# A change to a kernel

A Trainium2 kernel in raw Bass. Each change is traced through the code before it is run; then its result is given, and at the end why.

## The inputs

From the reference program:

~~~python
kernel_name = 'mk_gnn_resnorm_d1_gnn_r32_89f8e5'
_drawn_inputs = setup_inputs
def setup_inputs(seed: int=0):
    np.random.seed(seed)
    _w = jnp.asarray
    def _rec_inputs():
        import jax
        import jax.numpy as jnp
        _gk = jax.random.key(seed)
        x = -0.0002117 + 1 * jax.random.normal(jax.random.fold_in(_gk, 1), (10000, 512), jnp.float32)
        src = jax.random.randint(jax.random.fold_in(_gk, 2), (10000,), 0, 10000, jnp.int32)
        dst = jnp.minimum((10000 * jax.random.uniform(jax.random.fold_in(_gk, 3), (10000,)) ** 2.0).astype(jnp.int32), 9999)
        _o = jnp.argsort(dst, stable=True)
        src = src[_o]
        dst = dst[_o]
        return (x, src, dst)
    x, src, dst = _rec_inputs()
    def _L0_gnn_setup():
        import jax, jax.numpy as jnp
        import numpy as np
        from functools import partial
        N_NODES = 50000
        N_EDGES = 5000
        D = 512
        N_LAYERS = 8
        LN_EPS = 1e-05
        def _layer_norm(x, g, b):
            mu = jnp.mean(x, axis=-1, keepdims=True)
            var = jnp.mean(jnp.square(x - mu), axis=-1, keepdims=True)
            return (x - mu) * jax.lax.rsqrt(var + LN_EPS) * g + b
        key = jax.random.key(seed)
        ks = jax.random.split(key, 4)
        features = jax.random.normal(ks[0], (N_NODES, D), dtype=jnp.float32)
        src = jax.random.randint(ks[1], (N_EDGES,), 0, N_NODES, dtype=jnp.int64)
        dst = jax.random.randint(ks[2], (N_EDGES,), 0, N_NODES, dtype=jnp.int64)
        Ws = jax.random.normal(ks[3], (N_LAYERS, D, D), dtype=jnp.float32) * (1.0 / np.sqrt(D))
        bs = jnp.zeros((N_LAYERS, D), dtype=jnp.float32)
        ln_g = jnp.ones((N_LAYERS, D), dtype=jnp.float32)
        ln_b = jnp.zeros((N_LAYERS, D), dtype=jnp.float32)
        return {'features': features, 'src': src, 'dst': dst, 'Ws': Ws, 'bs': bs, 'ln_g': ln_g, 'ln_b': ln_b}
    _L0_gnn_all = _L0_gnn_setup()
    _L0_gnn_in = {k: v for k, v in _L0_gnn_all.items() if k in ('Ws', 'bs', 'ln_g', 'ln_b')}
    del _L0_gnn_all
    return {'x': x, 'src': src, 'dst': dst, 'L0_gnn_Ws': _L0_gnn_in['Ws'], 'L0_gnn_bs': _L0_gnn_in['bs'], 'L0_gnn_ln_g': _L0_gnn_in['ln_g'], 'L0_gnn_ln_b': _L0_gnn_in['ln_b']}
def setup_inputs(seed=0):
    import zlib
    import numpy as np
    out = dict(_drawn_inputs(seed))
    spreads = {'L0_gnn_bs': (0.0, 0.1), 'L0_gnn_ln_g': (1.0, 0.2), 'L0_gnn_ln_b': (0.0, 0.1)}
    factors = {}
    for name, (base, spread) in spreads.items():
        noise = np.random.default_rng([zlib.crc32(name.encode()), seed]).standard_normal(out[name].shape)
        drawn = base * np.exp(spread * noise) if base else spread * noise
        out[name] = jnp.asarray(drawn.astype(out[name].dtype))
    for name, factor in factors.items():
        out[name] = (out[name] * factor).astype(out[name].dtype)
    return out
~~~

## The kernel

This version passes the check below. Parts that the changes do not touch are left out, as marked.

~~~python
import concourse.bass as bass
from concourse import mybir
from contextlib import ExitStack
N = 10000
E = 10000
D = 512
LAYERS = 8
EPS = 1e-5
P = 128
KB = D // P
ET = P - 1
NE = 80
NR = 80
PADDED = NR * P
GS = 5
SC = 8
RUN = 32
RUNS = 3
CR = RUN * P
UN = 2 * GS
# ... lines 21 to 28 left out
ROWS = PADDED + 1024
NT = NE + UN
TRIO = 3
# ... lines 32 to 44 left out
LC = LAYERS - 1
FAC_STEPS = 8
KINDS = 5
# ... lines 48 to 62 left out
def build(nc, x, src, dst, dst_prev, dst_row, Ws, bs, ln_g, ln_b, out):
    hbufs = [nc.dram_tensor(f"h_rows{i}", (ROWS, D), f32).ap() for i in range(2)]
    rank_d = nc.dram_tensor("node_rows", (P, NR), i32).ap()
    coef_d = nc.dram_tensor("row_factors", (KINDS, LC, SLACK + RUNS * CR), f32).ap()
    vec_d = nc.dram_tensor("row_vectors", (LAYERS, 2 * KINDS, D), f32).ap()
    abc_d = nc.dram_tensor("variance_terms", (LC, 3), f32).ap()
    outs_d = nc.dram_tensor("out_degrees", (PADDED, COLS), f32).ap()
    ctx = ExitStack()
    with ctx:
        def sb(n, s, d=f32):
            return ctx.enter_context(nc.sbuf_tensor(n, s, d))
        def sem(n):
            return ctx.enter_context(nc.semaphore(n))
        agg_t = sb("agg_t", [P, KB, PADDED])
        with nc.sbuf_tensor("dst_low_digits", [P, (NE - HT) // G, P, G], bf16) as kept_digits:
            dst_lo_a = kept_digits
        w_all = sb("w_all", [P, 2, KB, D], f32r)
        w_hi, w_lo = w_all[:, 0, :, :], w_all[:, 1, :, :]
        w_raw = sb("w_raw", [P, 2, D])
        b_rows = sb("b_rows", [P, D], f32r)
        b_raw = w_raw
        with nc.sbuf_tensor("rows", [P, UN, D], f32) as gathered:
# ... lines 85 to 94 stand in the diff
        co_fac_t = sb("constant_factors", [P, TRIO, P], f32r)
        iota = sb("iota", [P, P])
        ones_w = sb("ones_w", [P, P], f32r)
        negm = sb("negm", [2, 1])
        idx = sb("idx", [P, 2, NT + UN], i32)
        idx_now, idx_h = idx[:, 0, :], idx[:, 1, :]
        idx_f = idx[:, 0, 0:NR]
        by_tile = sb("by_tile", [P, 2, NT + AHEAD])
        wgt, rel = by_tile[:, 0, :], by_tile[:, 1, :]
        q0 = sb("q0", [1, NT], i32)
        lay_t = sb("lay_t", [1, LAYERS], i32)
        at_t = sb("at_t", [1, 6], i32)
        slot = sb("slot", [P, UN + 2], i32)
        quads_t = slot[0:1, UN:UN + 2]
        small = sb("small", [P, 25])
        stats = small[:, 0:12].rearrange("p (a b) -> p a b", b=6)
        mv = small[:, 12:16].rearrange("p (a b) -> p a b", b=2)
        var, rstd, mhalf, zcol = small[:, 16:18], small[:, 18:20], small[:, 20:21], small[:, 21:25]
        ps_g = ctx.enter_context(nc.psum_tensor("ps_a", [P, GS, KB, P], f32))
        ps_a = [ps_g[:, i, :, :] for i in range(GS)]
        ps_y = [ctx.enter_context(nc.psum_tensor(f"ps_y{i}", [P, D], f32)) for i in range(2)]
        ps_z = ctx.enter_context(nc.psum_tensor("ps_z", [P, D], f32))
        ps_l = [ps_g[:, 2 * i:2 * i + 2, :, :].rearrange("p a k n -> p (a k n)") for i in range(2)]
# ... lines 118 to 124 stand in the diff
        def view(flat, shape, d):
            if d is not f32:
                flat = flat.bitcast(d)
            if len(shape) == 3:
                flat = flat.rearrange("p (a b) -> p a b", b=shape[2])
            if len(shape) == 4:
                flat = flat.rearrange("p (a b c) -> p a b c", b=shape[2], c=shape[3])
            if len(shape) == 5:
                flat = flat.rearrange("p (a b c d) -> p a b c d", b=shape[2], c=shape[3], d=shape[4])
            return flat
        def words(shape, d):
            size = 1
            for n in shape[1:]:
                size *= n
            return size * (2 if d is bf16 else 4) // 4
        def part(shape, d=f32):
            n = words(shape, d)
            flat = agg_t[:, :, :].rearrange("p k n -> p (k n)")[0:shape[0], Space.at:Space.at + n]
            Space.at += n
            return view(flat, shape, d)
        def lent(home, at, shape, d=f32):
            return view(home[0:shape[0], at:at + words(shape, d)], shape, d)
        w_raw_f = w_raw[:, :, :].rearrange("p a n -> p (a n)")
        rows_f = rows[:, :, :].rearrange("p a n -> p (a n)")
# ... lines 149 to 153 left out
        ramp = lent(w_raw_f, 0, [P, P, G], bf16)
        zero_row = part([P, D])
# ... lines 156 to 165 left out
        ones_r = lent(rows_f, 0, [P, NC * P])
        outs, ins = part([NR, P]), part([NR, P])
        outs_c = lent(rows_f, NC * P, [NR, P, COLS])
        w_ring = [rows[:, 6 + n, :] for n in range(4)]
# ... lines 170 to 173 left out
        only, mixed, plain = part([NR, P]), part([NR, P]), part([NR, P])
# ... lines 175 to 178 left out
        before = part([NR, NC])
# ... lines 180 to 184 left out
        dtab = lent(rows_f, NC * P + P * COLS, [P, NE, COLS])
# ... lines 186 to 191 left out
        is_new, into, order = part([P, NE]), part([P, NE]), part([P, NE])
        cut = part([P, 2])
# ... lines 194 to 199 left out
        p_b, p_g, p_z = [part([LC, D]) for _ in range(3)]
        Space.at = spot
        Space.at = spot - 2 * words([P, 2, CE], bf16)
        v_hi = part([LC, 3, D], f32r)
        Space.at = spot
        v_lo = lent(rows_f, NC * P, [LC, 3, D], f32r)
        c_cols = part([P, KB, LC * 9])
        b_stats, b_mv, b_var, b_rstd = part([LC, 6]), part([LC, 2]), part([LC, 1]), part([LC, 1])
        u_stats, u_mv = part([LC, 3, 6]), part([LC, 3, 2])
        abc = part([LC, 3])
# ... lines 210 to 217 left out
        over = Space.at
# ... lines 219 to 221 left out
        after, Space.at = Space.at, spot
        src_hi_t = part([NR, NE * P], bf16)
        src_lo_t = part([P, NE * P], bf16)
        spot = Space.at = max(after, Space.at)
        dst_hi_t = part([NR, NE * P], bf16)
        dst_lo_t = part([P, NE * P], bf16)
        after, Space.at = Space.at, spot
        put_hi, put_lo = part([P, 2 * CT // G, NR, G], bf16), part([P, 2 * CT // G, P, G], bf16)
        put_v = part([P, 2 * CT // G, 7, NR, G], bf16)
        assert Space.at <= after
        assert after <= KB * PADDED, after
        Space.at = spot
        sum_p, sum_n = part([P, 2, P, G], bf16), part([P, 2, RUNS * RUN, G], bf16)
        sum_v = part([P, 2, 3, RUNS * RUN, G], bf16)
        assert Space.at <= after
        Space.at = over
        cls, scans = part([NR, NC, P]), part([NR, NC, P])
# ... lines 239 to 245 stand in the diff
        col_sum, col_scan, pos = [part([P, NC, NE]) for _ in range(3)]
        l_v, l_g, l_p = part([LC, 3, D]), part([LC, D]), part([LC, D])
        l_u, l_b = l_v[:, 0, :], l_v[:, 1, :]
        assert Space.at <= over + words([P, NE, NR + P], bf16), (Space.at, over)
        def dst_low(pack):
            return (dst_lo_a, pack) if pack < (NE - HT) // G else (dst_lo_z, pack - (NE - HT) // G)
        GX = 4
        Space.at = (GX - 1) * PADDED + (NR // GX - 1) * D
        f_stats, f_mean = part([P, FS, 6]), part([P, 2 * FS, 2])
        f_var, f_rstd, f_shift = part([P, 2 * FS]), part([P, 2 * FS]), part([P, 2 * FS])
        assert GX == KB and Space.at <= KB * PADDED
        def final_rows(t, n):
            at = t // GX * D
            return agg_t[0:n, t % GX, at:at + D]
        prm_in = sem("parameters_in")
        bst_ok = sem("bias_stats_made")
        z_ok = sem("constant_rows_normalised")
# ... lines 263 to 276 left out
        q_step = sem("pool_count_steps")
        ends_ok = sem("edge_ends_made")
        lay_ok = sem("layer_counts_made")
        q0_ok = sem("first_columns_made")
        rank_ok = sem("node_rows_made")
        rank_st = sem("node_rows_stored")
        rank_in = sem("node_rows_in")
        w0_in = sem("first_weights_in")
        ss_hot = sem("sum_one_hots_made")
        ss_sel = sem("sum_weights_made")
        ss_mm = sem("sums_added")
        ss_done = sem("constant_sums_made")
        vari_ok = sem("row_variances_made")
        sqrt_ok = sem("row_roots_made")
        fac_ok = sem("row_factors_made")
        fac_step = sem("row_factor_steps")
        fh_ok = sem("row_factors_high_made")
        fl_ok = sem("row_factors_low_made")
# ... lines 295 to 300 stand in the diff
        co_h = sem("constant_gelu_done")
        co_st = [sem(f"constant_rows_stored{k}") for k in range(TRIO)]
        co_tick = sem("constant_ticks")
        hot_ok = sem("one_hots_made")
        hist_ok = sem("histograms_done")
        turn_ok = sem("one_hots_turned")
        turned = sem("turned_one_hots_kept")
        val_ok = sem("lookup_values_ready")
        lk_ok = sem("lookup_rows_out")
        lk_ev = sem("lookup_rows_copied")
        mk_ok = sem("lookup_rows_masked")
        rd_ok = sem("lookup_rows_summed")
        fl_ev = sem("lookup_sums_kept")
        sc_in = sem("flagged_one_hots_made")
        sc_ok = sem("flagged_chunk_added")
        sums_ok = sem("row_sums_made")
        pre_ok = sem("prefix_done")
# ... lines 318 to 334 left out
        h_clear = sem("h_cleared")
        prev_in = sem("dst_prev_in")
        tick = sem("pool_ticks")
        g_in = [sem(f"rows_gathered{k}") for k in range(UN)]
# ... lines 339 to 383 left out
        def layer_counts(eng, L, earlier=None):
            word = eng.value_load(lay_t[0:1, L:L + 1], min_val=0, max_val=(1 << 21) - 1)
            pairs = within(word & 255, 0, NR // 2 - PAIRS_MIN) + PAIRS_MIN
            its = within((word >> 8) & 255, 0, NE // UN - ITS_MIN) + ITS_MIN
            trios = within(word >> 16, 0, N // (TRIO * P) + 1 - TRIOS_MIN) + TRIOS_MIN if L > 0 else 0
# ... lines 389 to 391 left out
        def place(eng, n, most):
            return eng.value_load(at_t[0:1, n:n + 1], min_val=SLACK if n in (2, 3) else 0, max_val=most)
        def tile_at(first, group, size):
            return within(first + group * size, 0, NT - size)
        def column(eng, t, first_row):
            row = eng.value_load(q0[0:1, bass.ds(t, 1)], min_val=SLACK, max_val=ROWS)
            return within(row - first_row, 0, PADDED - P)
        def trio_row(rb, g):
            return within(rb - (g + 1) * (TRIO * P), 0, SLACK + PADDED - TRIO * P)
        def both(factors):
            return factors.bitcast(f32r).unsqueeze(0).to_broadcast([2, KINDS, TRIO * P])
# ... lines 403 to 412 left out
        def _(sp):
# ... lines 414 to 417 left out
            for tile, table in ((p_b, bs), (p_g, ln_g), (p_z, ln_b)):
                sp.dma_start(tile, table[0:LC, :]).then_inc(prm_in, 16)
# ... lines 420 to 423 left out
            for n in range(2):
                sp.dma_start(coef_d[n * 3:n * 3 + 2, :, 0:SLACK].rearrange("a l (b n) -> (a l) b n", b=2),
                             b_rows[32:32 + 2 * LC, 0:SLACK // 2].bitcast(f32).unsqueeze(1).to_broadcast([2 * LC, 2, SLACK // 2]))\
                  .then_inc(fill_st, 16)
            sp.dma_start(coef_d[2, :, :].rearrange("l (p n) -> p l n", n=P),
                         ones_w[0:(SLACK + RUNS * CR) // P, :].bitcast(f32).unsqueeze(1).to_broadcast([(SLACK + RUNS * CR) // P, LC, P]))\
              .then_inc(fill_st, 16)
            def clear(h):
                sp.dma_start(h.rearrange("(a p) n -> p a n", p=P),
                             zero_row.unsqueeze(1).to_broadcast([P, ROWS // P, D])).then_inc(h_clear, 16)
# ... lines 434 to 439 left out
            for n in range(4, KB * LC):
# ... lines 441 to 444 left out
            sp.wait_ge(u_mm, KB * LC)
# ... lines 446 to 449 left out
            for n in (0, 3):
                kinds = min(3, KINDS - n)
                sp.dma_start(vec_d[1:LAYERS, n:n + kinds, :], v_hi[:, 0:kinds, :].bitcast(f32)).then_inc(vec_st, 16)
            sp.wait_ge(vl_ok, 1)
            for n in (0, 3):
                kinds = min(3, KINDS - n)
                sp.dma_start(vec_d[1:LAYERS, KINDS + n:KINDS + n + kinds, :], v_lo[:, 0:kinds, :].bitcast(f32)).then_inc(vec_st, 16)
            sp.wait_ge(us_ok, 2)
            sp.dma_start(abc_d, abc).then_inc(ab_st, 16)
            sp.wait_ge(ab_st, 16)
            sp.dma_start(abc_b, abc_d.partition_broadcast(P)).then_inc(ab_in, 16)
            sp.wait_ge(lay_ok, 1)
            chunks = place(sp, 5, RUNS)
            sp.sem_inc(fac_st, 16)
            with sp.Fori(0, chunks) as c:
                for n, made_ok, halves in ((0, fh_ok, fac_hi), (3, fl_ok, fac_lo)):
                    sp.wait_ge(made_ok, c * 2 + 2)
                    sp.sem_inc(sp_tick, 1)
                    sp.dma_start(coef_d[n:n + 2, :, bass.ds(c * CR + SLACK, CR)].rearrange("k l (p n) -> p (k l) n", n=RUN),
# ... lines 469 to 474 stand in the diff
            sp.wait_ge(lay_ok, 1)
            sp.wait_ge(q0_ok, 1)
            rb = place(sp, 3, ROWS)
            qb = place(sp, 2, ROWS)
            def weights(L, q):
                sp.wait_ge(w_ok, done(L * KB + q - 1))
                if q == 0:
                    sp.wait_ge(b_ok, done(L))
                sp.dma_start(w_raw[:, q % 2, :], Ws[L, q * P:(q + 1) * P, :]).then_inc(raw_in[q % 2], 16)
            counts = layer_counts(sp, 0)
            for L in range(LAYERS):
                pairs, its, _, pb, ib, _ = counts
                base = pb * 2
                first_row = rb if L > 0 else qb
                if L > 0:
                    for q in range(2, KB):
                        weights(L, q)
                    sp.wait_ge(w_ok, done(L * KB + KB - 1))
                    sp.dma_start(b_raw[0:2, 0, :], bs[L, :].partition_broadcast(2)).then_inc(b_in, 16)
                sp.wait_ge(agg_ok, done(ib * UN + its * UN))
                sp.sem_inc(sp_tick, 1)
                sp.dma_start(gam, ln_g[L, :].partition_broadcast(P)).then_inc(gb_in, 16)
                sp.dma_start(bet, ln_b[L, :].partition_broadcast(P)).then_inc(gb_in, 16)
                if L + 1 < LAYERS:
                    counts = layer_counts(sp, L + 1, counts)
                if L + 1 < LAYERS:
                    for q in range(2):
                        weights(L + 1, q)
                    with sp.Fori(0, pairs) as pair:
                        c = pair * 2
                        for k in range(2):
# ... lines 506 to 508 left out
                            sp.dma_start(hbufs[L % 2][bass.ds(within(first_row + (c + k) * P, 0, ROWS - P), P), :], made[k])\
# ... lines 510 to 513 left out
            def load(q):
                sp.dma_start(agg_t[:, :, bass.ds(q * D, D)],
                             x[bass.ds(q * D, D), :].rearrange("(k p) n -> p k n", p=P)).then_inc(x_in, 16)
# ... lines 517 to 526 left out
            at = (QUADS - 1) * D
            for k in range(FULL % GX):
                sp.dma_start(agg_t[:, k, at:at + D], x[at + k * P:at + k * P + P, :]).then_inc(x_in, 16)
# ... lines 530 to 535 left out
        def _(pool):
# ... lines 537 to 563 left out
            def link(ins):
                steps[0] += 1
                ins.then_inc(q_step, 1)
                pool.wait_ge(q_step, steps[0])
# ... lines 568 to 570 left out
            link(g.tensor_tensor(b_rstd, b_var, mhalf[0:LC, :], ALU.pow))
# ... lines 572 to 605 left out
            scaled(at_f[:, 4:5], at_f[:, 1:2], (SC - 1) / 2, SC)
# ... lines 607 to 626 left out
            for n, size, extra in ((0, 2 * P, 1), (1, UN * ET, 0), (2, TRIO * P, 0)):
# ... lines 628 to 642 left out
            link(g.tensor_scalar(quad_f[:, 0:1], quad_f[:, 0:1], float(QUADS - 2), None, ALU.min))
            link(g.tensor_copy(quads_t, quad_f))
            g.engine_nop().then_inc(lay_ok, 1)
            pool.wait_ge(w0_in, 16 * KB)
            for n in range(KB):
                pool.wait_ge(wh_ok, n + 1)
                g.tensor_tensor(w_lo[:, n, :], w_ring[n], w_hi[:, n, :].bitcast(f32), ALU.subtract).then_inc(w_ok, 1)
            pool.wait_ge(vh_ok, 1)
            pool.wait_ge(deg_ok, 1)
            g.tensor_tensor(v_lo, l_v, v_hi.bitcast(f32), ALU.subtract).then_inc(vl_ok, 1)
            pool.wait_ge(vec_st, 64)
            pool.wait_ge(w_ok, done(KB))
            def turn(L, table, ib, group, landed=None):
                i = ib * UN + group * UN
                for k in range(UN):
                    if k % GS == 0:
                        pool.wait_ge(ix_ok, ib * 2 + group * 2 + (L * 2 + k // GS + 1))
# ... lines 660 to 667 stand in the diff
                     .then_inc(g_in[k], 16)
            def load_factors(L, n):
                own = coef_d[:, L - 1, bass.ds(trio_row(rb, n), TRIO * P)]
                g.dma_start(co_fac.rearrange("r a n -> r (a n)"), both(own)).then_inc(co_in, 16)
            def sum_stage(L, table, its, ib, pb, constants):
                landed = None
                if L > 0:
                    with pool.Fori(1, constants[0]) as n:
                        pool.wait_ge(co_pe, (constants[1] + n) * TRIO)
                        pool.sem_inc(tick, 1)
                        load_factors(L, n)
                    stored(pb * 2)
                    landed = constants[0] + constants[1]
                with pool.Fori(0, its) as group:
                    turn(L, table, ib, group, landed)
            def low(j, c, k):
                pool.wait_ge(hi_ok, done(j + 1))
                pool.sem_inc(tick, 1)
                g.tensor_tensor(s_lo[:, k, :, :], agg_t[:, :, bass.ds(c * P, P)], s_hi[:, k, :, :].bitcast(f32),
                                ALU.subtract).then_inc(lo_ok, 1)
            def inverse(j, k):
                pool.wait_ge(mv_ok, done(j + 1))
                pool.sem_inc(tick, 1)
# ... lines 691 to 699 left out
                    for k in range(2):
                        low(base + c + k + 2, c + k + 2, k)
                        inverse(base + c + k, k)
                inverse(base + nb - 2, 0)
                inverse(base + nb - 1, 1)
            def stored(n):
                for k in range(2):
                    pool.wait_ge(h_st[k], 16 + n * 8)
                    pool.sem_inc(tick, 1)
            counts, rb = layer_counts(pool, 0), place(pool, 3, ROWS)
            for L in range(LAYERS):
                pairs, its, trios, pb, ib, cb = counts
                sum_stage(L, hbufs[(L - 1) % 2] if L > 0 else x, its, ib, pb, (trios, cb))
                if L + 1 < LAYERS:
                    counts = layer_counts(pool, L + 1, counts)
                if L + 1 < LAYERS:
                    pool.wait_ge(agg_ok, done(ib * UN + its * UN))
# ... lines 717 to 722 stand in the diff
            g.engine_nop().then_inc(lo_ok, 2)
            stored(pb * 2 + pairs * 2)
            pool.wait_ge(rank_in, 16)
            def gather(t, n):
                if t >= FS:
                    pool.wait_ge(f_sum, t - FS + 1)
                g.indirect_dma_start(out=rows[0:n, t % FS, :], out_offset=None, in_=hbufs[(LAYERS - 1) % 2][:, :],
                                     in_offset=bass.IndirectOffsetOnAxis(ap=idx_f[0:n, t:t + 1], axis=0))\
                 .then_inc(hf_in[t % FS], 16)
            for t, n in TILES[0:FS]:
                gather(t, n)
            for q, (first, last) in enumerate(GROUPS):
                for t, n in TILES[first + FS:last + FS]:
                    gather(t, n)
                own = places(q)
                pool.wait_ge(f_ve, q + 1)
                g.tensor_tensor(f_rstd[:, own], f_var[:, own], mhalf[:, :].to_broadcast([P, own.stop - own.start]),
                                ALU.pow).then_inc(f_rs, 1)
        @block.vector
        def _(dve):
# ... lines 743 to 746 left out
            def link(ins):
                steps[0] += 1
                ins.then_inc(v_step, 1)
                dve.wait_ge(v_step, steps[0])
# ... lines 751 to 1029 left out
                link(v.tensor_copy(pieces[:, 2 + n, :], look[:, KEPT[LEVELS + 2 + n], :]))
            for c in range(CH):
                k = c % 2
                if c >= 2:
                    dve.wait_ge(put_ok, c - 1)
                own = slice(c * CT, c * CT + CT)
                packs = slice(k * CT // G, (k + 1) * CT // G)
                for hot, n, digits in ((put_lo, 1, P), (put_hi, 0, NR)):
                    form = [P, CT // G, digits, G]
                    v.tensor_tensor(hot[:, packs, :, :], ramp[:, 0:digits, :].unsqueeze(1).to_broadcast(form),
                                    packed(spot_b[:, n, own]).unsqueeze(2).to_broadcast(form), ALU.is_equal)\
                     .then_inc(v_step, 1)
                steps[0] += 2
                dve.wait_ge(v_step, steps[0])
                for h in range(CT // G):
                    form = [P, 7, NR, G]
                    mine = slice(c * CT + h * G, c * CT + h * G + G)
                    v.tensor_tensor(put_v[:, packs.start + h, :, :, :],
# ... lines 1048 to 1053 stand in the diff
            v.tensor_copy(new_b, new_i).then_inc(news_ok, 1)
            link(v.tensor_copy(got_w.rearrange(flat), ps_f[1][:, 0:3 * NE]))
            link(v.tensor_copy(pieces[:, 4:7, :], got_w))
            link(v.tensor_scalar(got_i[:, 1, :], got_i[:, 1, :], 1, None, ALU.logical_shift_right))
            dve.wait_ge(rank_st, 16)
            for index, n in ((idx_now, 0), (idx_h, 2)):
                link(v.scalar_tensor_tensor(index[:, 0:NE], got_i[:, n, :], float(P), got_i[:, n + 1, :],
                                            ALU.mult, ALU.add))
            def select(i, k):
                return v.tensor_scalar(sel[:, k % GS, :], iota[:, :], rel[:, bass.ds(i, 1)], wgt[:, bass.ds(i, 1)],
                                       ALU.is_equal, ALU.mult)
# ... lines 1065 to 1074 stand in the diff
            link(v.tensor_tensor(wgt[:, 0:NE], got_w[:, 0, :], got_w[:, 2, :], ALU.add))
            dve.wait_ge(rel_ok, 1)
            link(v.tensor_copy(rel[:, 0:NE], ps_f[2][:, 0:NE]))
            link(v.tensor_copy(sum_q[:, 0:NE], ps_f[3][:, 0:NE]))
            link(v.tensor_tensor_scan(scan_q, ones[:, 0:NT], sum_q, 0.0, ALU.mult, ALU.add))
            link(v.tensor_tensor(scan_q, scan_q, sum_q, ALU.subtract))
            link(v.tensor_scalar(past_q, iota[:, 0:NT], cut[:, 0:1], float(SLACK), ALU.is_ge, ALU.add))
            link(v.tensor_tensor(q0[:, :], scan_q[0:1, :], past_q[0:1, :], ALU.add))
            v.tensor_copy(at_t[0:1, 2:3], q0[0:1, bass.ds(first_tile, 1)]).then_inc(q0_ok, 1)
            dve.wait_ge(q0_ok, 1)
            qb = place(dve, 2, ROWS)
            link(v.scalar_tensor_tensor(target, past_q[:, 0:NE], float(-SLACK), scan_q[:, 0:NE], ALU.add, ALU.add))
            link(v.tensor_tensor(got_i[:, 0, :], target, rel[:, 0:NE], ALU.add))
            link(v.tensor_scalar(got_i[:, 1, :], got_i[:, 0, :], 5, P - 1, ALU.logical_shift_right, ALU.bitwise_and))
            link(v.tensor_copy(spot_b[:, 0, :], got_i[:, 1, :]))
# ... lines 1090 to 1096 stand in the diff
                    dve.wait_ge(ss_mm, done(group * 2 + (h - 1)))
                    dve.sem_inc(dve_tick, 1)
                    for hot, n, digits in ((sum_p, 0, P), (sum_n, 1, RUNS * RUN)):
                        form = [P, digits, G]
                        v.tensor_tensor(hot[:, h, :, :], ramp[:, 0:digits, :],
                                        spot_b[:, n, own].unsqueeze(1).to_broadcast(form), ALU.is_equal).then_inc(ss_hot, 1)
                    dve.wait_ge(ss_hot, group * 4 + (h * 2 + 2))
                    form = [P, 3, RUNS * RUN, G]
                    v.tensor_tensor(sum_v[:, h, :, :, :], sum_n[:, h, :, :].unsqueeze(1).to_broadcast(form),
                                    pieces[:, 4:7, own].unsqueeze(2).to_broadcast(form), ALU.mult).then_inc(ss_sel, 1)
            dve.wait_ge(ss_done, 1)
            cols = RUNS * RUN
            link(v.tensor_copy(row_s, ps_f[0][:, 0:cols]))
            for n in range(1, 3):
# ... lines 1111 to 1117 stand in the diff
                made_steps = [0]
                def step(ins):
                    made_steps[0] += 1
                    ins.then_inc(fac_step, 1)
                    dve.wait_ge(fac_step, c * FAC_STEPS + made_steps[0])
                each = row_s[:, bass.ds(c * RUN, RUN)].unsqueeze(1).to_broadcast(form)
                dve.wait_ge(fac_st, c * 32 + 16)
                dve.sem_inc(dve_tick, 1)
                step(v.tensor_tensor(vari, each, term(0), ALU.mult))
                step(v.tensor_tensor(vari, vari, term(1), ALU.add))
                step(v.tensor_tensor(vari, vari, each, ALU.mult))
                step(v.tensor_tensor(vari, vari, term(2), ALU.add))
                v.tensor_scalar(vari, vari, EPS, None, ALU.max).then_inc(vari_ok, 1)
                dve.wait_ge(sqrt_ok, c + 1)
                step(v.reciprocal(root, root))
                step(v.tensor_tensor(work, root, root, ALU.mult))
                step(v.tensor_tensor(work, work, vari, ALU.mult))
# ... lines 1135 to 1139 left out
                for n, factor in ((1, root), (0, vari)):
                    dve.wait_ge(fh_ok, c * 2 + (2 - n))
                    dve.sem_inc(dve_tick, 1)
                    v.tensor_tensor(fac_lo[:, n, :, :], factor, fac_hi[:, n, :, :].bitcast(f32), ALU.subtract).then_inc(fl_ok, 1)
                assert made_steps[0] == FAC_STEPS
            def first_tiles(L):
                for half in range(2):
                    if L > 0:
                        indices(L, first_mixed + half * GS, half)
                tile = first_mixed if L > 0 else first_tile
                for k in range(AHEAD - 1):
                    select(tile + k, k).then_inc(sel_ok, 1)
            def zero_tail(at):
                v.tensor_copy(agg_t[:, :, bass.ds(at * P, 2 * P)],
                              zcol[:, :].unsqueeze(2).to_broadcast([P, KB, 2 * P])).then_inc(v_tail, 1)
            def sum_stage(L, its, pb, ib, nb, constants):
# ... lines 1156 to 1159 left out
                v.memset(agg_t[:, :, 0:1], 0.0).then_inc(zero_ok, 1)
                if L == 0:
# ... lines 1162 to 1164 left out
                    v.tensor_copy(agg_t[:, :, bass.ds(within(rb - qb, 0, PADDED - 1), 1)], zcol[:, :].unsqueeze(2)).then_inc(zero_ok, 1)
                tile, first_row = (first_mixed, rb) if L > 0 else (first_tile, qb)
                def tiles():
                    with dve.Fori(0, its) as group:
                        t = tile_at(tile, group, UN)
                        i = ib * UN + group * UN
                        for k in range(UN):
# ... lines 1172 to 1176 left out
                            col = agg_t[:, :, bass.ds(r0, 1)]
                            v.tensor_tensor(col, ps_a[k % GS][:, :, 0:1], col, ALU.add).then_inc(edge_ok, 1)
                            if k % GS == GS - 1:
                                indices(L, t + k // GS * GS + UN, k // GS)
# ... lines 1181 to 1197 left out
                if L > 0:
# ... lines 1199 to 1202 left out
                    dve.wait_ge(co_pe, (cb + trios) * TRIO)
                    dve.sem_inc(dve_tick, 1)
                select(tile + AHEAD - 1, AHEAD - 1).then_inc(sel_ok, 1)
                if L > 0:
                    dve.wait_ge(co_h, done((cb + trios) * TRIO))
                    dve.sem_inc(dve_tick, 1)
                tiles()
                if L + 1 < LAYERS:
                    dve.wait_ge(ix_ok, ib * 2 + its * 2 + (L * 2 + 2))
                    dve.wait_ge(sel_ok, ib * UN + its * UN + (L + 1) * AHEAD)
                    dve.sem_inc(dve_tick, 1)
                    first_tiles(L + 1)
            def centre(j, k):
# ... lines 1216 to 1223 left out
                v.scalar_tensor_tensor(ps_t[k], ps_y[k][:, :], mv[:, k, 0:1], gam,
                                       ALU.subtract, ALU.mult).then_inc(t_ok, 1)
            def scale(j, k):
                dve.wait_ge(t_ok, done(j + 1))
                dve.sem_inc(dve_tick, 1)
                dve.wait_ge(rs_ok, done(j + 1))
                v.scalar_tensor_tensor(ps_t[k], ps_t[k], rstd[:, k:k + 1], bet,
                                       ALU.mult, ALU.add).then_inc(u_ok, 1)
            def w_stage(L, pairs, pb):
                base, nb = pb * 2, pairs * 2
                dve.wait_ge(gb_in, (L + 1) * 32)
                dve.sem_inc(dve_tick, 1)
                centre(base, 0)
                with dve.Fori(0, pairs - 1) as pair:
                    j = base + pair * 2
                    for k in range(2):
                        centre(j + k + 1, 1 - k)
                        scale(j + k, k)
                scale(base + nb - 2, 0)
                centre(base + nb - 1, 1)
# ... lines 1244 to 1252 stand in the diff
                if L + 1 < LAYERS:
                    counts = layer_counts(dve, L + 1, counts)
                w_stage(L, pairs, pb)
            def add(t, n):
                dve.wait_ge(hf_in[t % FS], 16 * (t // FS + 1))
                own = final_rows(t, n)
                v.tensor_tensor(own, own, rows[0:n, t % FS, :], ALU.add).then_inc(f_sum, 1)
            def spread(t, n):
                dve.wait_ge(f_sum, t + 1)
                v.bn_stats(f_stats[0:n, t % FS, :], final_rows(t, n)).then_inc(f_st, 1)
            def mean(t, n):
                dve.wait_ge(f_st, t + 1)
                v.bn_aggr(f_mean[0:n, t % (2 * FS), :], f_stats[0:n, t % FS, :]).then_inc(f_mv, 1)
            def shift(q):
                own = places(q)
                dve.wait_ge(f_rs, q + 1)
                v.scalar_tensor_tensor(f_shift[:, own], f_mean[:, own, 0], -1.0, f_rstd[:, own],
# ... lines 1270 to 1285 left out
        def _(act):
# ... lines 1287 to 1289 left out
            for k in range(TRIO):
                act.sem_inc(co_st[k], 16)
# ... lines 1292 to 1306 left out
            def turn(m):
# ... lines 1308 to 1310 left out
                a.activation(table[:, m // 2 * D:m // 2 * D + D], ps_z[0:rows_n, :], ACT.Copy).then_inc(sturned, 1)
# ... lines 1312 to 1315 left out
            a.activation(c_cols.rearrange("p k (l n) -> p k l n", n=9)[:, :, :, 0],
                         ps_z[:, 0:KB * LC].rearrange("p (k l) -> p k l", l=LC), ACT.Copy).then_inc(cz_ok, 1)
            for q in range((LEVELS + 1) * CH, LOOKUPS * CH):
                if q == (LEVELS + 2) * CH:
                    act.wait_ge(u_mm, KB * LC)
                    act.wait_ge(lb_in, 48)
                    a.activation(l_u, ps_z[0:LC, :], ACT.Copy).then_inc(u_ev, 1)
# ... lines 1323 to 1334 left out
            act.wait_ge(lay_ok, 1)
            act.wait_ge(q0_ok, 1)
            chunks = place(act, 5, RUNS)
            with act.Fori(0, chunks) as c:
                act.wait_ge(vari_ok, c + 1)
                act.sem_inc(act_tick, 1)
                act.wait_ge(fac_st, c * 32 + 16)
                act.sem_inc(act_tick, 1)
                a.activation(root, vari, ACT.Sqrt).then_inc(sqrt_ok, 1)
                for n, factor in ((1, root), (0, vari)):
                    act.wait_ge(fac_ok, c * 2 + (2 - n))
                    act.sem_inc(act_tick, 1)
                    a.activation(fac_hi[:, n, :, :], factor, ACT.Copy).then_inc(fh_ok, 1)
# ... lines 1348 to 1351 left out
            first_tile, first_mixed = place(act, 0, NE), place(act, 1, NE)
            qb, rb = place(act, 2, ROWS), place(act, 3, ROWS)
            def constant_trio(L, n, g):
                row = trio_row(rb, g)
                def store(k):
                    hold(co_h, done(n * TRIO + k + 1))
                    act.dma_start(hbufs[L % 2][bass.ds(row + k * P, P), :], co_out[:, k, :]).then_inc(co_st[k], 16)
                for k in range(TRIO):
                    hold(co_pe, n * TRIO + k + 1)
                    hold(co_st[k], n * 16 + 16)
                    a.activation(co_out[:, k, :], ps_co[k], ACT.Gelu).then_inc(co_h, 1)
                    if k > 0:
                        store(k - 1)
                store(TRIO - 1)
# ... lines 1366 to 1368 left out
            def sum_stage(L, its, pb, ib):
# ... lines 1370 to 1372 left out
                tile, first_row = (first_mixed, rb) if L > 0 else (first_tile, qb)
                with act.Fori(0, its) as group:
                    t = tile_at(tile, group, UN)
                    for k in range(UN):
                        i = ib * UN + group * UN
# ... lines 1378 to 1380 left out
                        a.activation(agg_t[:, :, bass.ds(r0 + 1, P - 1)], ps_a[k % GS][:, :, 1:P], ACT.Copy)\
                         .then_inc(ev_ok, 1)
            def high(j, c, k):
                hold(y_ok, done(j - 1))
                a.activation(s_hi[:, k, :, :], agg_t[:, :, bass.ds(c * P, P)], ACT.Copy).then_inc(hi_ok, 1)
# ... lines 1386 to 1392 left out
            def w_stage(L, pairs, its, pb, ib):
# ... lines 1394 to 1396 left out
                hold(ev_ok, done(ib * UN + its * UN))
                hold(edge_ok, done(ib * UN + its * UN))
                for n in range(3):
                    high(base + n, n, n % 2)
                with act.Fori(0, pairs - 2) as pair:
                    c = pair * 2
                    for k in range(2):
                        j = base + c
                        high(j + k + 3, c + k + 3, 1 - k)
                        gelu(j + k, j, k, L + 1 == LAYERS, bass.ds(within(rb + (c + k) * P, 0, ROWS - P), P))
                high(base + nb - 1, nb - 1, 1)
                for n in range(4, 0, -1):
                    gelu(base + nb - n, base + nb - n - n % 2, n % 2, L + 1 == LAYERS,
                         bass.ds(within(rb + (nb - n) * P, 0, ROWS - P), P))
# ... lines 1411 to 1435 left out
        def _(pe):
# ... lines 1437 to 1475 left out
            def look_up(q):
# ... lines 1477 to 1489 left out
                for h in range(2):
                    m = mm(ps_l[q % 2][:, h * D:h * D + D], values,
                           high[:, c * CE + h * D:c * CE + h * D + D], start=True, stop=True)
# ... lines 1493 to 1509 left out
            def turn_constants():
                pe.wait_ge(c_ok, 1)
                pe.wait_ge(sturned, 4 * CH)
                for k in range(KB):
                    m = nc.tensor.transpose(ps_z[:, k * LC:k * LC + LC], p_b[:, k * P:k * P + P],
                                            ident_f[0:LC, 0:LC])
                m.then_inc(ct_ok, 1)
            def multiply(n):
# ... lines 1518 to 1521 left out
                mm(ps_z[0:LC, :], c_cols[:, n % KB, at:at + LC], w_ring[n % 4], start=n == 0,
                   stop=n == KB * LC - 1).then_inc(u_mm, 1)
# ... lines 1524 to 1566 left out
                pe.wait_ge(keep_ok, 1)
                pe.wait_ge(rank_ok, 1)
                pe.wait_ge(u_ev, 1)
                places(0)
            for lev in range(LEVELS):
                lookup(lev)
            lookup(REAL, turn_constants)
            lookup(LEVELS + 1)
            lookup(LEVELS + 2, first_places)
            lookup(LEVELS + 3)
            for c in range(CH):
                k = c % 2
                for j in range(CT):
                    t, pack = c * CT + j, (k * CT + j) // G
                    if j % G == 0:
                        pe.wait_ge(put_in, t // G + 1)
                    mm(ps_f[0][:, 0:4 * NE].rearrange("p (a b) -> p a b", b=NE), put_lo[:, pack, :, j % G],
                       put_v[:, pack, 0:4, :, j % G], start=t == 0, stop=t == NE - 1)
# ... lines 1585 to 1595 stand in the diff
            mm(sums, ident_b, nothing, start=True, stop=False)
            with pe.Fori(0, groups) as group:
                for h in range(2):
                    pe.wait_ge(ss_sel, group * 2 + (h + 1))
                    pe.sem_inc(pe_tick, 1)
                    for j in range(G):
                        m = mm(sums.rearrange("p (a b) -> p a b", a=3), sum_p[:, h, :, j], sum_v[:, h, :, :, j],
                               start=False, stop=False)
                    m.then_inc(ss_mm, 1)
            mm(sums, ident_b, nothing, start=False, stop=True).then_inc(ss_done, 1)
            def constant_stage(L, pb, trios, cb):
                pe.wait_ge(t_ok, done(pb * 2))
                pe.sem_inc(pe_tick, 1)
                with pe.Fori(0, trios) as g:
                    pe.wait_ge(co_in, (cb + g) * 16 + (L + 1) * 16)
                    pe.sem_inc(pe_tick, 1)
                    for k in range(TRIO):
                        pe.wait_ge(co_h, done((cb + g) * TRIO - TRIO + k + 1))
                        pe.sem_inc(pe_tick, 1)
                        mm(ps_co[k], co_fac[:, k, :], co_vec, start=True, stop=True).then_inc(co_pe, 1)
            def sum_stage(L, its, ib):
                with pe.Fori(0, its) as group:
                    for k in range(UN):
                        i = ib * UN + group * UN
# ... lines 1620 to 1623 left out
                        for b in range(KB):
                            m = mm(ps_a[k % GS][:, b, :], rows[:, k, b * P:(b + 1) * P], sel[:, k % GS, :],
                                   start=True, stop=True)
                        m.then_inc(agg_ok, 1)
            def bridge(L, pb):
# ... lines 1629 to 1632 left out
                for _ in range(BRIDGE):
# ... lines 1634 to 1667 left out
def kernel(x, src, dst, L0_gnn_Ws, L0_gnn_bs, L0_gnn_ln_g, L0_gnn_ln_b):
# ... lines 1669 to 1685 left out
    args.append(nc.dram_tensor("out_0", (N, D), f32, kind="ExternalOutput").ap())
    build(nc, *args)
    return run(nc, [arrays], core_ids=[0]).results[0]["out_0"]
~~~

## The check

Each version is built for the chip and then run in the instruction-level simulator with its race detector on. The run must end, and the outputs must be finite and agree with the reference within bounds. A version can fail by a data race, a semaphore race, a deadlock, NaN or inf, wrong values, a read of memory that it has not written, or a refusal by the build. The simulator fills memory that was never written with NaN and refuses most reads of bytes that still belong to an earlier tile.

## Change 1, to the kernel above

~~~diff
--- before.py
+++ after.py
@@ -85,10 +85,11 @@
             rows = gathered
         s_hi = sb("s_hi", [P, 2, KB, P], f32r)
         s_lo = sb("s_lo", [P, 2, KB, P], f32r)
-        sb("rows_rest", [P, UN - 5, D])
+        sb("rows_made", [P, 2, D])
         co_vec_t = sb("constant_vectors", [P, D], f32r)
+        sb("rows_rest", [P, UN - 7, D])
         made = [rows[:, 4, :], rows[:, 5, :]]
-        gam, bet = rows[:, 6, :], rows[:, 7, :]
+        gam, bet = rows[:, 8, :], rows[:, 9, :]
         with nc.sbuf_tensor("sel", [P, GS, P], f32) as selections:
             sel = selections
         sb("sel_first", [P, GS - TRIO, P])
@@ -118,7 +119,7 @@
         ps_f = [ps_g[:, i, :, :].rearrange("p k n -> p (k n)") for i in range(GS)]
         ps_r = [ps_f[4][:, 0:CT], ps_y[0][:, 0:CT]]
         ps_co = [ps_y[0][:, :], ps_y[1][:, :], ps_f[3]]
-        co_out, co_vec, co_fac = rows[:, 6:9, :], co_vec_t[0:2 * KINDS, :], co_fac_t[0:2 * KINDS, :, :]
+        co_out, co_vec, co_fac = rows[:, 7:10, :], co_vec_t[0:2 * KINDS, :], co_fac_t[0:2 * KINDS, :, :]
         ps_t = [ps_z[:, :], ps_f[4]]
         class Space:
             at = 0
@@ -239,7 +240,7 @@
         spot, Space.at = Space.at, over
         row_s, abc_b = part([P, RUNS * RUN]), part([P, LC, 3])
         vari, root, work = [part([P, LC, RUN]) for _ in range(3)]
-        fac_hi, fac_lo = [part([P, 2, LC, RUN], f32r) for _ in range(2)]
+        fac_hi, fac_lo = [lent(w_raw_f, n * 2 * LC * RUN, [P, 2, LC, RUN], f32r) for n in range(2)]
         assert Space.at <= spot
         Space.at = spot
         keep = part([P, NC, NE], bf16)
@@ -295,6 +296,7 @@
         vh_ok = sem("row_vectors_high_made")
         vl_ok = sem("row_vectors_low_made")
         fac_st = sem("row_factors_stored")
+        fac_all = sem("row_factors_landed")
         fill_st = sem("row_factors_filled")
         co_in = sem("constant_factors_in")
         co_pe = sem("constant_products_done")
@@ -469,6 +471,7 @@
                                  halves.bitcast(f32).rearrange("p k l n -> p (k l) n")).then_inc(fac_st, 16)
             sp.wait_ge(fac_st, chunks * 32 + 16)
             sp.sem_inc(sp_tick, 1)
+            sp.sem_inc(fac_all, 1)
             sp.wait_ge(fill_st, 48)
             sp.wait_ge(vec_st, 64)
             sp.wait_ge(h_clear, 32)
@@ -660,8 +663,11 @@
                         pool.sem_inc(tick, 1)
                         pool.wait_ge(agg_ok, done(i + k - GS))
                         pool.sem_inc(tick, 1)
-                    if 6 <= k < 6 + TRIO and L > 0:
-                        pool.wait_ge(co_st[k - 6], landed * 16 + 16)
+                    if k == 6 and L > 0:
+                        pool.wait_ge(co_pe, landed * TRIO)
+                        pool.sem_inc(tick, 1)
+                    if k > 6 and L > 0:
+                        pool.wait_ge(co_st[k - 7], landed * 16 + 16)
                         pool.sem_inc(tick, 1)
                     g.indirect_dma_start(out=rows[:, k, :], out_offset=None, in_=table[:, :],
                                          in_offset=bass.IndirectOffsetOnAxis(ap=slot[:, k:k + 1], axis=0))\
@@ -717,6 +723,8 @@
                     pool.sem_inc(tick, 1)
                     pool.wait_ge(sel_ok, ib * UN + its * UN + (L + 1) * AHEAD)
                     pool.sem_inc(tick, 1)
+                    if L == 0:
+                        pool.wait_ge(fac_all, 1)
                     g.dma_start(co_vec, vec_d[L + 1, :, :].bitcast(f32r)).then_inc(co_in, 16)
                     load_factors(L + 1, 0)
                 w_stage(pairs, pb)
@@ -1048,6 +1056,9 @@
                                     put_hi[:, packs.start + h, :, :].unsqueeze(1).to_broadcast(form),
                                     pieces[:, :, mine].unsqueeze(2).to_broadcast(form), ALU.mult)\
                      .then_inc(put_in, 1)
+            dve.wait_ge(lay_ok, 1)
+            first_tile, first_mixed, rb = place(dve, 0, NE), place(dve, 1, NE), place(dve, 3, ROWS)
+            groups, chunks = place(dve, 4, NE // SC), place(dve, 5, RUNS)
             dve.wait_ge(put_ok, CH)
             link(v.tensor_copy(got_i.rearrange(flat), ps_f[0][:, 0:4 * NE]))
             link(v.tensor_scalar(new_i, got_i[:, 1, :], 1, None, ALU.bitwise_and))
@@ -1065,10 +1076,6 @@
             def indices(L, t, half):
                 table = idx_h if L > 0 else idx_now
                 v.tensor_copy(slot[:, half * GS:half * GS + GS], table[:, bass.ds(t, GS)]).then_inc(ix_ok, 1)
-            dve.wait_ge(lay_ok, 1)
-            first_tile = place(dve, 0, NE)
-            first_mixed = place(dve, 1, NE)
-            rb = place(dve, 3, ROWS)
             for half in range(2):
                 indices(0, first_tile + half * GS, half)
             link(v.tensor_tensor(got_w[:, 0, :], got_w[:, 0, :], got_w[:, 1, :], ALU.add))
@@ -1090,7 +1097,6 @@
             link(v.tensor_scalar(got_i[:, 2, :], got_i[:, 0, :], 12, 5, ALU.logical_shift_right, ALU.logical_shift_left))
             link(v.tensor_scalar(got_i[:, 0, :], got_i[:, 0, :], RUN - 1, None, ALU.bitwise_and))
             link(v.tensor_tensor(spot_b[:, 1, :], got_i[:, 0, :], got_i[:, 2, :], ALU.add))
-            groups = place(dve, 4, NE // SC)
             with dve.Fori(0, groups) as group:
                 for h in range(2):
                     own = bass.ds(group * SC + h * G, G)
@@ -1111,7 +1117,6 @@
                 link(v.tensor_tensor(row_s, row_s, ps_f[0][:, n * cols:n * cols + cols], ALU.add))
             dve.wait_ge(ab_in, 16)
             form = [P, LC, RUN]
-            chunks = place(dve, 5, RUNS)
             def term(n):
                 return abc_b[:, :, n:n + 1].to_broadcast(form)
             with dve.Fori(0, chunks) as c:
@@ -1244,9 +1249,9 @@
                 scale(base + nb - 1, 1)
             first_tiles(0)
             counts = layer_counts(dve, 0)
-            dve.wait_ge(fac_st, chunks * 32 + 16)
+            dve.wait_ge(fl_ok, chunks * 2)
             dve.sem_inc(dve_tick, 1)
-            link(v.memset(agg_t[:, :, 1:4 * P], 0.0))
+            dve.wait_ge(h_clear, 32)
             for L in range(LAYERS):
                 pairs, its, trios, pb, ib, cb = counts
                 sum_stage(L, its, pb, ib, pairs * 2, (trios, cb))
@@ -1585,11 +1590,11 @@
                     m = mm(ps_f[1][:, 0:3 * NE].rearrange("p (a b) -> p a b", b=NE), put_lo[:, pack, :, j % G],
                            put_v[:, pack, 4:7, :, j % G], start=t == 0, stop=t == NE - 1)
                 m.then_inc(put_ok, 1)
+            pe.wait_ge(lay_ok, 1)
+            groups = place(pe, 4, NE // SC)
             pe.wait_ge(news_ok, 1)
             mm(ps_f[2][:, 0:NE], upto_b, new_b, start=True, stop=True)
             mm(ps_f[3][:, 0:NE], ones_b, new_b, start=True, stop=True).then_inc(rel_ok, 1)
-            pe.wait_ge(lay_ok, 1)
-            groups = place(pe, 4, NE // SC)
             sums = ps_f[0][:, 0:3 * RUNS * RUN]
             nothing = zero_row.bitcast(bf16)[:, 0:3 * RUNS * RUN]
             pe.wait_ge(ss_sel, 1)
~~~

### Trace

1. The hunks in order.
- Rows overlay: `rows_made` [P,2,D], `co_vec_t`, then `rows_rest` [P,UN-7,D]; `gam`, `bet` go from rows 6,7 to 8,9.
- `co_out` goes from rows 6:9 to 7:10.
- `fac_hi`, `fac_lo` move from `agg_t` to `w_raw`.
- A semaphore `fac_all` is added; SP increments it after `fac_st`.
- Pool `turn`: k = 6 waits `co_pe`, k = 7..9 wait `co_st[k-7]`.
- Pool waits `fac_all` once, at L == 0.
- DVE waits `lay_ok` and reads `at_t` words 0, 1, 3, 4, 5 earlier; the old reads go away.
- DVE drops its final `fac_st` wait and `memset(agg_t[:, :, 1:4 * P])`, and gains waits on `fl_ok` and `h_clear`.
- PE waits `lay_ok` before `news_ok`.

2. Overlay sum. `rows` is UN·D = 5120 words, 10 rows. `s_hi` takes 2·4·128 = 1024 words (rows 0,1) and `s_lo` rows 2,3. `rows_made` is rows 4,5, `co_vec_t` row 6, `rows_rest` 3 rows, 7..9. The total is 10 as before, so `sel` and later tensors keep their addresses. `made` stays on rows 4,5 and matches the hole.

3. Row 6 is now both a gather target and `co_vec`. Who reads `co_vec` last before gather k = 6 of layer L? Only `mm(ps_co[k], co_fac[:, k, :], co_vec, ...).then_inc(co_pe, 1)`. `landed = constants[0] + constants[1]`, trios of this layer plus earlier ones, so `landed * TRIO` is the count after the layer's last product. With cb = 0 and trios = 5 that is 15, and the 15th increment comes from the last product. The increment sits on the matmul, which the Trainium skill (PSUM page) calls a completion signal. Closed.

4. The other direction: `co_vec` for L+1 is loaded after Pool's `agg_ok, done(ib * UN + its * UN)`, so every matmul on row 6 of layer L has ended. During the W stage rows 0..5 and 8,9 are used; row 6 is not. The load is counted by `co_in`. PE waits `(cb + g) * 16 + (L + 1) * 16`; at L = 1, cb = 0, g = 0 this is 32, one vector load plus one factor load, exactly those issued. For g = 1 it is 48, with the next factor load. Both must be complete, so the shared semaphore does not pass early: the next factor load waits for `co_pe`.

5. Rows 7..9 as `co_out`. ACT writes row 7+k and stores it with `co_st[k]`. Gather k = 7, 8, 9 wait `co_st[0..2]` at `landed * 16 + 16`; the extra 16 is the `act.sem_inc(co_st[k], 16)` at the start. Each `co_st[k]` has one store in flight, since ACT holds it before reusing the slot. Closed.

6. `gam` and `bet` now share rows 8,9 with `co_out[1]` and `co_out[2]`. SP loads them after `agg_ok` of the layer; those matmuls read gathers that had waited for the stores. Next, can ACT write `co_out[1]` for L+1 while DVE reads `gam`? PE's products wait `t_ok, done(pb * 2)`, which covers the `centre` reads of `gam`. `scale` reads `bet` and increments `u_ok`; `co_out[2]` = row 9 follows ACT's own gelus on the rows that `scale` produced. ACT's gelu wait is in lines left out, but a gelu must wait for its input, and the old layout needed the same for `co_out[1]` on row 7, old `bet`. No reader loses cover.

7. Could the new `co_pe` wait hang Pool? PE's constant stage needs `t_ok` of the earlier layers, `co_in` (loads issued in the layer before and in the Fori before `turn`) and `co_h` from ACT. None needs a gather of the same layer. The old wait on k = 6 for `co_st[0]` was stronger. No cycle.

8. `fac_hi`, `fac_lo` in `w_raw`. Each is 2·7·32 = 448 words: 0..447 and 448..895 of 1024. f32r is 4 bytes, and `lent` bitcasts and reshapes 4-D, so the views are legal. `ramp` starts at word 0 too. Its last printed readers are the `sum_p`/`sum_n` one-hots, with `dve.wait_ge(ss_hot, ...)` after them; ACT writes `fac_hi` only after `fac_ok`, made by DVE after `ss_done`. Ordered. DVE writes `fac_lo` itself, after `fh_ok`.

9. The next writer of `w_raw` is SP in `weights(1, q)`. SP has passed `fac_st, chunks * 32 + 16`: 16 from its own increment and two DMAs per chunk, so all reads of both halves have landed. DVE's reads of `fac_hi` end at `fl_ok`, which SP waited for. The layer-0 bias load is in left-out lines, and no printed line puts a bias load in this window.

10. DVE no longer waits for the full count of the stores of factors. Who then orders `load_factors(1, 0)`, a read of `coef_d`? SP's `sem_inc(fac_all, 1)` follows its own full `fac_st` wait, and Pool waits `fac_all` before the first read. Later layers follow in Pool order. `fac_all` precedes SP's `fill_st` wait; like the old DVE wait on `fac_st`, it rests on the full `fac_st` count. Whatever cover for the fills the removed line gave, `fac_all` gives Pool too, so the change takes none away. SP reaches `fac_all` without needing any layer-0 gather, hence no cycle.

11. Scratch in `agg_t` before layer 0. Removing the `fac_st` wait leaves `zero_row`, source of the two clears. `h_clear` collects 16 per clear, two clears, 32, and DVE waits for 32 before the `zero_ok` writes. `vari` and `root` are read by ACT up to `fh_ok`, which DVE waited for; `fl_ok, chunks * 2` covers DVE's own last reads, two per chunk. `abc` was read before `ab_in`. `first_tiles(0)` runs before the wait but writes only `sel`. The old memset also came after it, so an eviction ahead of `zero_ok` would have been erased there.

12. Does the memset's absence expose stale columns? It cleared columns 1..511, four chunks. Layer 0 writes column 0 (`memset`), window r0+1..r0+127 for each tile by ACT, the edge column by DVE, and column rb-qb. Successive windows begin at the last row of the former, or one past it at the zeroed column. A gap inside 512 columns arises only if the layer has fewer rows than that. With dst = 10000·u², the expected number of distinct destinations is 10000·∫(1−exp(−0.5/√t))dt, above 5000; layer 0 may take only part of them, but its windows likely pass column 512 before the end, and `zero_tail` serves the far end. Likely closed for these inputs.

13. Early `lay_ok` waits. DVE reads words 0, 1, 3, 4, 5, which Pool wrote before `lay_ok`; DVE itself writes only word 2, later. A hang would need Pool's counts to depend on `put_ok` or `news_ok`. After `lay_ok` Pool first takes `w0_in`, `wh_ok`, `vh_ok`; the part before is partly left out, and its printed lines wait only for Pool's own `q_step`. Nothing printed closes a cycle.

14. Weighing. No printed line yields a certain fault. The riskiest new access is gather k = 6 over `co_vec`, closed by `pool.wait_ge(co_pe, landed * TRIO)`; next is the column coverage of step 12, closed by the row count. The remaining doubt is the moved `lay_ok` wait and unseen users of `w_raw`. The forecast is a pass.

Verdict before the run: it passes the check (chance of passing: 81 in 100).

### Result

The version passed the check. It also gave the right result on a Trainium2 chip.

## Why change 1 passed

A near version failed with a data race:

~~~text
RaceCondition: Single-core race (core 0)
READ(row_factors) without proper synchronization with prior op WRITE(row_factors) that updates row_factors_stored to 32, but this READ only waited on row_factors_stored >= 16. Both are SDMA packets (numbered per (queue, engine) ring, over the whole run, in the order their producers registered them): prior is packets on HWDGE queue of SP (qSPDynamicHW) engines 0,1,2,3,4,5,6,7,8,9,10,11,12,13,14,15 (#54 on engine 0); current is packets on SWDGE queue 0 (qPoolDynamic) engines 0,1 (#111 on engine 0): different DMA queues, and nothing but a waited semaphore orders packets across queues. Remedy: wai [cut]
[cut]
~~~

From that version to this one:

~~~diff
--- before.py
+++ after.py
@@ -297,4 +297,5 @@
         vl_ok = sem("row_vectors_low_made")
         fac_st = sem("row_factors_stored")
+        fac_all = sem("row_factors_landed")
         fill_st = sem("row_factors_filled")
         co_in = sem("constant_factors_in")
@@ -471,4 +472,5 @@
             sp.wait_ge(fac_st, chunks * 32 + 16)
             sp.sem_inc(sp_tick, 1)
+            sp.sem_inc(fac_all, 1)
             sp.wait_ge(fill_st, 48)
             sp.wait_ge(vec_st, 64)
@@ -722,4 +724,6 @@
                     pool.wait_ge(sel_ok, ib * UN + its * UN + (L + 1) * AHEAD)
                     pool.sem_inc(tick, 1)
+                    if L == 0:
+                        pool.wait_ge(fac_all, 1)
                     g.dma_start(co_vec, vec_d[L + 1, :, :].bitcast(f32r)).then_inc(co_in, 16)
                     load_factors(L + 1, 0)
~~~

The easiest place to break was the first `load_factors(1, 0)`. It makes Pool read `coef_d` from DRAM, while SP stores the factors there on another queue.

The change removes DVE's `dve.wait_ge(fac_st, chunks * 32 + 16)`, through which Pool had been ordered behind those stores. The new `dve.wait_ge(fl_ok, chunks * 2)` covers only the making of the halves. What keeps the read right is `sp.sem_inc(fac_all, 1)` after SP's full `fac_st` wait, met by `pool.wait_ge(fac_all, 1)` before the loads at `L == 0`.

The near version differs only by those lines and the semaphore. Its message has an SWDGE read of `row_factors` ordered only by `row_factors_stored >= 16`, against an SP write that takes the count to 32. The 16 is likely `dve.wait_ge(fac_st, c * 32 + 16)` or ACT's twin at c = 0, and the read is likely `load_factors(1, 0)`.

The rule comes from the message: only a waited semaphore orders packets across queues. The Trainium skill's DMA page agrees that a dependent DMA needs the first one's full completion count. The shared rows hold as well: `pool.wait_ge(co_pe, landed * TRIO)` protects `co_vec` on row 6. The chip's right result is reported separately from the simulator pass.

The trace in hindsight. The forecast was right. Step 10 decided it: it asked who orders `load_factors(1, 0)` once DVE's wait was gone, and closed on `fac_all`.
Step 7 is false in "The old wait on k = 6 for `co_st[0]` was stronger". `store(0)` is issued after the `k` = 1 activation, so that wait implied only `landed * 3 - 1` products; the new one asks for `landed * 3`, all three of the last trio. The absence of a cycle does not depend on this.
Steps 6, 9 and 13 rested partly on left-out lines: ACT's gelu wait, the layer-0 bias load, and Pool's code before `lay_ok`. The pass settles these for the tested inputs, together with the column coverage of step 12.

To carry over. When a wait on DMA stores is weakened to one on the making of their source, look for readers of the stored DRAM on other queues that were ordered only through it, and check that each has its own path from the full completion count.
